# A change to a kernel

A Trainium2 kernel in raw Bass. Each change is traced through the code before it is run; then its result is given, and at the end why.

## The inputs

From the reference program:

~~~python
kernel_name = 'mk_gnn_preln_d4_gnn_r8_98f856'
~~~

The reference program's inputs, by name, type and shape:

~~~text
x: float32 [6250, 256]
src: int32 [100000]
dst: int32 [100000]
edge_type_11: int32 [100000]
L0_gnn_W_l: float32 [256, 256]
L0_gnn_W_r: float32 [256, 256]
L0_gnn_att: float32 [4, 64]
L0_gnn_bias: float32 [256]
L0_gnn_W1: float32 [256, 256]
L0_gnn_b1: float32 [256]
L0_gnn_W2: float32 [256, 256]
L0_gnn_b2: float32 [256]
L0_gnn_gamma1: float32 [256]
L0_gnn_beta1: float32 [256]
L0_gnn_gamma2: float32 [256]
L0_gnn_beta2: float32 [256]
L1_gnn_weight: float32 [256, 256]
L1_gnn_bias: float32 [256]
L1_gnn_alpha: float32 [11, 1]
L2_gnn_W1_msg: float32 [256, 256]
L2_gnn_b1_msg: float32 [256]
L2_gnn_W1_self: float32 [256, 256]
L2_gnn_b1_self: float32 [256]
L2_gnn_W2_msg: float32 [256, 256]
L2_gnn_b2_msg: float32 [256]
L2_gnn_W2_self: float32 [256, 256]
L2_gnn_b2_self: float32 [256]
L3_gnn_W_u: float32 [8, 256]
L3_gnn_b_u: float32 [8]
L3_gnn_W_v: float32 [8, 256]
~~~

## The kernel

This version passes the check below. Parts that the changes do not touch are left out, as marked.

~~~python
from contextlib import ExitStack
import numpy as np
import concourse.bass as bass
from concourse import mybir
F32 = mybir.dt.float32
I32 = mybir.dt.int32
BF16 = mybir.dt.bfloat16
ALU = mybir.AluOpType
ACT = mybir.ActivationFunctionType
AX = mybir.AxisListType
P = 128
N, D, E = (6250, 256, 100000)
NT = -(-N // P)
NP = NT * P
# ... lines 15 to 23 left out
VG = 4
NU = NV // VG
GS = 2 * VG
EG = 4
# ... lines 28 to 31 left out
WT = D + HEADS3
# ... lines 33 to 35 left out
GT = 7
# ... lines 37 to 42 left out
        self.sem, self.base = (sem, 0)
class U:
    def __init__(self, val, c):
        self.val, self.c = (val, c)
class Turn:
    def __init__(self, val, c, total, inside):
        self.val, self.c, self.total, self.inside = val, c, total, inside
    def has(self, lag):
        return self.inside or 0 <= self.c - lag < self.total
    def at(self, lag):
        return U(self.val - lag, self.c - lag)
def turns(eng, total, body, lag, steady=None, written_out=False):
# ... lines 55 to 70 left out
def build(nc, t, out):
    with ExitStack() as top:
        made = {}
        def own(name):
            made[name] = made.get(name, 0) + 1
            return name if made[name] == 1 else f'{name}_{made[name]}'
        def sb(name, shape, dt=F32, ctx=top):
            return ctx.enter_context(nc.sbuf_tensor(own(name), shape, dt))
        def bank(name, ctx):
            return ctx.enter_context(nc.psum_tensor(own(name), [P, 512], F32))
        def sem(name):
            return top.enter_context(nc.semaphore(name))
        A = sb('regionA', [P, NT * 264])
        B = sb('regionB', [P, NT * 266])
        C = sb('regionC', [P, NT * 264])
# ... lines 86 to 95 left out
        A256, B256, C256 = (tiles(A, D), tiles(B, D), tiles(C, D))
        ident = sb('ident', [P, P])
# ... lines 98 to 108 left out
        deg = sb('deg', [P, NT])
# ... lines 110 to 114 left out
        T0, T1, T2, T3 = (dram(f'table{i}', [NP, D]) for i in range(4))
# ... lines 116 to 125 left out
        x_d = dram('x_kept', [NP, D])
# ... lines 127 to 129 left out
        s_st = Count(sem('s_st'))
        s_back = Count(sem('s_back'))
        s_zero = Count(sem('s_zero'))
        s_x = [sem(f's_x{g}') for g in range(GT)]
        own_v, own_a, own_p = (sem(f's_own_{k}') for k in 'vap')
        src_full = [sem(f's_src_full{b}') for b in (0, 1)]
        src_free = [sem(f's_src_free{b}') for b in (0, 1)]
        tr_full = [sem(f's_tr_full{b}') for b in (0, 1)]
        lhs_full = [sem(f's_lhs_full{b}') for b in (0, 1)]
        mid_full = [sem(f's_mid_full{b}') for b in (0, 1)]
        act_full = [sem(f's_act_full{b}') for b in (0, 1)]
        res_full = [sem(f's_res_full{b}') for b in (0, 1)]
# ... lines 142 to 147 left out
        aux_full = [sem(f's_aux_full{b}') for b in (0, 1)]
# ... lines 149 to 153 left out
        s_units = Count(sem('s_units'))
        ring_free = [sem(f's_ring_free{b}') for b in range(RG)]
        hot_ready = [sem(f's_hot_ready{b}') for b in (0, 1)]
        s_add = Count(sem('s_add'))
# ... lines 158 to 164 left out
        def at_tile(view, v):
            return view[:, bass.ds(v, 1), :].rearrange('p a c -> p (a c)')
        def load(sp, dst, src, **kw):
            sp.dma_start(dst, src, **kw).then_inc(s_in.sem, 16)
            s_in.base += 16
        def loaded(eng):
            eng.wait_ge(s_in.sem, s_in.base)
        def phase():
            return nc.Block()
# ... lines 174 to 177 left out
        with ExitStack() as ctx:
# ... lines 179 to 201 left out
            with phase() as block:
# ... lines 203 to 233 left out
                def _(g):
# ... lines 235 to 241 left out
                    g.affine_select(out=ident[:, :], in_=ident[:, :], compare_op=ALU.not_equal, fill=1.0, base=0, pattern=[[-1, P]], channel_multiplier=1).then_inc(own_p, 1)
# ... lines 243 to 253 left out
                def _(v):
                    v.memset(B256[:, NT - 1, :], 0.0).then_inc(own_v, 1)
# ... lines 256 to 313 left out
                    for c in range(SB):
                        n = min(P, ET - c * P)
                        v.wait_ge(tr_full[1], 1)
                        v.sem_inc(tr_full[1], -1)
# ... lines 318 to 362 left out
                    v.sem_inc(lhs_full[0], 1)
                    for c in range(SB):
                        n = min(P, S - c * P)
                        v.wait_ge(tr_full[0], 1)
                        v.sem_inc(tr_full[0], -1)
# ... lines 368 to 375 left out
                def _(te):
                    te.wait_ge(src_full[0], 1)
                    te.sem_inc(src_full[0], -1)
                    for c in range(SB):
# ... lines 380 to 382 left out
                        te.transpose(pss[1][:, 0:P], srowe[:, c, :], ident[:, :])
                        te.transpose(pss[1][0:1, P:2 * P], ntf[:, c:c + 1], ident[:, :])
                        te.transpose(pss[1][0:1, 2 * P:3 * P], pair[:, c:c + 1], ident[:, :]).then_inc(tr_full[1], 1)
                    te.wait_ge(res_free[1], 1)
                    te.sem_inc(res_free[1], -1)
                    te.wait_ge(lhs_full[0], 1)
                    te.sem_inc(lhs_full[0], -1)
                    for c in range(SB):
                        if c:
                            te.wait_ge(res_free[0], 1)
                            te.sem_inc(res_free[0], -1)
                        te.transpose(pss[0][:, 0:P], rrow[:, c, :], ident[:, :])
                        te.transpose(pss[0][:, P:2 * P], srow[:, c, :], ident[:, :])
                        te.transpose(pss[0][:, 2 * P:3 * P], wrow[:, c, :], ident[:, :]).then_inc(tr_full[0], 1)
# ... lines 397 to 405 stand in the diff
                        def _(sp):
                            beside(sp)
                    @block.vector
# ... lines 409 to 417 stand in the diff
                        v.sem_inc(own_v, -1)
                        v.tensor_tensor(qo, me, mo, ALU.subtract).then_inc(own_v, 1)
                        v.wait_ge(own_v, 1)
                        v.sem_inc(own_v, -1)
                        v.tensor_tensor(me, me, mo, ALU.add).then_inc(own_v, 1)
                        v.wait_ge(own_v, 1)
                        v.sem_inc(own_v, -1)
                        v.tensor_tensor(qo, qo, qo, ALU.mult).then_inc(own_v, 1)
                        v.wait_ge(own_v, 1)
# ... lines 427 to 443 left out
                    def _(a):
                        a.wait_ge(ping, 1)
                        a.sem_inc(ping, -1)
                        a.activation(rstd[:, :], rstd[:, :], ACT.Sqrt, bias=eps[:, 0:1]).then_inc(pong, 1)
        def dense_loop(nsrc, ncols, wload, pre, post, mid_bias=False, nrows=0, save=None, beside=None, self_stages=(), gpsimd=None, prepare=None, first_in=None):
            with ExitStack() as ctx:
                W = sb('weights', [P, max(2 * nsrc, 4 if mid_bias else 2), ncols], F32, ctx)
                rows = sb('bias_rows', [P, nrows, D], F32, ctx) if nrows else None
                mb = sb('mid_bias', [P, 2], F32, ctx) if mid_bias else None
                hs = sb('src_tile', [P, 2, nsrc, D], F32, ctx)
                hT = sb('src_tile_T', [P, 2, 2 * nsrc, P], F32, ctx)
                uT = sb('mid_T', [P, 2, 2, P], F32, ctx) if mid_bias else None
                psT = [bank(f'psT{b}', ctx) for b in (0, 1)]
                psO = [bank(f'psO{b}', ctx) for b in (0, 1)]
                psM = [bank(f'psM{b}', ctx) for b in (0, 1)]
                with phase() as block:
                    @block.sync
                    def _(sp):
                        if first_in:
                            first_in(sp)
                        wload(sp, W, rows, mb)
                        sp.wait_ge(s_in.sem, s_in.base)
                        sp.sem_inc(src_full[0], 1)
                        sp.sem_inc(aux_full[0], 1)
                        sp.sem_inc(aux_full[1], 1)
                        if save:
                            for g in range(GT):
                                sp.wait_ge(s_add.sem, 2 + (g + 1) * GT + s_add.base)
                                for table, view in save:
                                    sp.dma_start(table[g * GT * P:(g + 1) * GT * P, :].rearrange('(t p) c -> p t c', p=P), view[:, g * GT:(g + 1) * GT, :]).then_inc(s_st.sem, 16)
                                    s_st.base += 16
                            sp.wait_ge(s_st.sem, s_st.base)
                    @block.scalar
                    def _(a):
                        a.wait_ge(aux_full[1], 1)
                        a.sem_inc(aux_full[1], -1)
                        if beside:
                            beside(a)
                        def fill(u):
# ... lines 483 to 488 left out
                            pre(a, u, hs[:, b]).then_inc(hot_full[b], 1)
                        def copyT(u):
                            b = u.c % 2
                            a.wait_ge(tr_full[b], 1)
                            a.sem_inc(tr_full[b], -1)
                            a.activation(hT[:, b].rearrange('p k n -> p (k n)'), psT[b][:, 0:2 * nsrc * P], ACT.Copy).then_inc(lhs_full[b], 1)
# ... lines 495 to 516 left out
                    def _(te):
# ... lines 518 to 521 left out
                        def trans(u):
                            b = u.c % 2
                            te.wait_ge(hot_full[b], 1)
                            te.sem_inc(hot_full[b], -1)
                            for k in range(2 * nsrc):
                                x = te.transpose(psT[b][:, k * P:(k + 1) * P], hs[:, b, k // 2, k % 2 * P:(k % 2 + 1) * P], ident[:, :])
                            x.then_inc(tr_full[b], 1)
                        def midmm(u):
                            b = u.c % 2
                            te.wait_ge(lhs_full[b], 1)
                            te.sem_inc(lhs_full[b], -1)
# ... lines 533 to 537 left out
                        def mm(u):
                            b = u.c % 2
                            if uT is None:
                                te.wait_ge(lhs_full[b], 1)
                                te.sem_inc(lhs_full[b], -1)
# ... lines 543 to 548 left out
                            te.wait_ge(s_add.sem, u.val + 1 + s_add.base)
# ... lines 550 to 570 left out
                    def _(v):
                        v.wait_ge(aux_full[0], 1)
                        v.sem_inc(aux_full[0], -1)
# ... lines 574 to 593 left out
                        elif self_stages:
                            leak_, sum_, logit_ = self_stages
                            def leak(u):
                                leak_(v, u, rows)
                            def total(u):
                                sum_(v, u, rows)
# ... lines 600 to 615 left out
                        def _(g):
                            gpsimd(g, rows)
                s_add.base += NT + 2
        def ln_pre(view, keep=None):
            def pre(a, u, hs):
                scale, bias = (rstd[:, bass.ds(u.val, 1)], nmr[:, bass.ds(u.val, 1)])
                if keep is not None:
                    a.activation(at_tile(keep, u.val), at_tile(view, u.val), ACT.Relu, bias=bias, scale=scale)
                return a.activation(hs[:, 0, :], at_tile(view, u.val), ACT.Relu, bias=bias, scale=scale)
            return pre
        def bcast_row(ap):
            return ap.rearrange('(a n) -> a n', a=1).partition_broadcast(P).rearrange('q a n -> q (a n)')
        def kchunks(w):
            return w.rearrange('(k p) n -> p k n', p=P)
        def segment_softmax(LG, logits, heads, room, peak=None, beside=None, by_step=False):
            H = 4
# ... lines 632 to 642 left out
            with ExitStack() as ctx:
                carry = sb('carry', [P, SB, 3, H], F32, ctx)
                dstrow = sb('dstrow', [P, SB, P], F32, ctx)
                ps = [bank(f'ps_s{b}', ctx) for b in (0, 1)]
                psE = [bank(f'ps_e{b}', ctx) for b in (0, 1)]
                for h0 in range(0, heads, H):
                    mine = logits[:, :, h0:h0 + H]
                    with phase() as block:
                        @block.sync
                        def _(sp):
                            if h0 == 0:
                                load(sp, dstrow[:, :, :], dst_d.rearrange('p (c e) -> p c e', e=P))
                                if by_step:
                                    load(sp, valid, step_d.rearrange('p (c e) -> p c e', e=P))
                                    load(sp, etcol, et_d, allow_slow_non_contiguous=True)
                                loaded(sp)
                                sp.sem_inc(aux_full[0], 1)
# ... lines 660 to 716 left out
                        def _(v):
# ... lines 718 to 836 left out
                            for c in range(SB):
# ... lines 838 to 840 left out
                                v.tensor_copy(carry[:, c, :, :], ps[b][:, 0:3 * H].rearrange('p (k h) -> p k h', h=H)).then_inc(own_v, 1)
# ... lines 842 to 863 left out
                            for c in range(SB):
# ... lines 865 to 867 left out
                                v.tensor_copy(mine[:, c * P:(c + 1) * P, :], ps[b][:, 0:512].rearrange('p (h s) -> p s h', s=P)).then_inc(own_v, 1)
# ... lines 869 to 888 left out
                        def _(a):
                            if beside:
                                beside(a)
                            for h in range(H):
                                a.wait_ge(ping, 1)
                                a.sem_inc(ping, -1)
                                x = a.activation(RL[:, h], RL[:, h], ACT.Exp)
                            x.then_inc(hot_full[0], 1)
# ... lines 897 to 902 left out
        def add_visits(v, u, regs, acc, ps, width, nbank):
            nt = of_visits(v, node_of, u.val * VG, regs, NT - 1)
            for j in range(VG):
                v.wait_ge(step_full, 1)
                v.sem_inc(step_full, -1)
                v.wait_ge(s_add.sem, u.val * VG + (j + nbank) + s_add.base)
                dst_ = at_tile(acc, nt[j])
                v.tensor_tensor(dst_, dst_, ps[(u.c * VG + j) % nbank][:, 0:width], ALU.add).then_inc(s_add.sem, 1)
# ... lines 911 to 915 left out
        def s_add_start(v, nbank):
            v.sem_inc(s_add.sem, nbank)
        def landed_groups(sp, s_rows, used, unused, ring, behind, by, top, keep=None, kept=None):
# ... lines 919 to 941 left out
        def gather(g, table, rows_of, s_rows, ring, per, free, idx):
            wide = 2 * per
            steps = ET // wide
            def bring(u):
                at = u.c % ring * wide
                g.tensor_copy(idx[:, at:at + wide], gidx[:, bass.ds(u.val * wide, wide)]).then_inc(own_p, 1)
# ... lines 948 to 956 left out
            for t_ in turns(g, steps, ring, 1):
# ... lines 958 to 965 left out
        def plain_pass(name, table, room, acc, acc_flat, weighted, fold=None, own=None):
            NB, HB, LATE = (12, 4, 3)
            s_rows = plain_rows
            with ExitStack() as ctx:
                G = part(room, 0, [RG * EG, D])
                idx = sb('gather_rows', [P, 2 * RG * EG], I32, ctx)
                hot = sb('hot', [P, HB, GS, P], F32, ctx)
                wgt = sb('step_weights', [P, S], F32, ctx) if weighted else None
                banks = [bank(f'ps_p{i}', ctx) for i in range(NB // 2)]
                ps = [banks[i // 2][:, i % 2 * D:(i % 2 + 1) * D] for i in range(NB)]
                if fold:
                    parts = part(fold[1], 0, [2, CHAINS + 1, D])
# ... lines 978 to 984 stand in the diff
                    psW = bank('ps_own', ctx)
                def beside(u):
                    return u.c % 2 == 0 and (not isinstance(u.val, int) or u.val // 2 < NT)
                with phase() as block:
                    @block.sync
                    def _(sp):
                        if weighted:
                            load(sp, wgt[:, :], wgt_d)
                        if fold:
                            for b in (0, 1):
# ... lines 995 to 1001 stand in the diff
                            sp.sem_inc(aux_full[1], 1)
                        landed_groups(sp, s_rows, s_units, 0, RG, RG - 2, units_by, NU)
                    @block.scalar
                    def _(a):
                        def sums_in(u):
                            b = u.c // 2 % 2
                            if beside(u):
                                a.wait_ge(src_free[b], 1)
                                a.sem_inc(src_free[b], -1)
                                a.dma_start(parts[:, b, 0:CHAINS, :], scat.rearrange('(k n) c -> n k c', k=CHAINS)[bass.ds(u.val * (P // 2), P), :, :]).then_inc(s_load[b].sem, 16)
                        def own_fill(u):
                            if beside(u):
                                a.activation(h_tile[:, :], at_tile(own[0], u.val // 2), ACT.Copy).then_inc(mid_full[0], 1)
                        def own_copyT(u):
                            if beside(u):
                                a.wait_ge(tr_full[0], 1)
                                a.sem_inc(tr_full[0], -1)
                                a.activation(hT[:, :, :].rearrange('p k n -> p (k n)'), psH[:, 0:2 * P], ACT.Copy).then_inc(lhs_full[0], 1)
                        if own:
                            for t_ in turns(a, NU, 2, 1, steady=2 * (NT - 1), written_out=True):
# ... lines 1022 to 1025 left out
                        if fold:
                            for t_ in turns(a, 2 * NT, 4, 0, written_out=True):
                                sums_in(t_.at(0))
                    @block.gpsimd
                    def _(g):
                        gather(g, table, lambda k: G[:, k, :], s_rows, RG, EG, ring_free, idx)
                    @block.tensor
                    def _(te):
                        slots, groups = registers(te, f'slot_{name}', VG), registers(te, f'group_{name}', 1)
                        def multiply(u):
                            b = u.c % HB
                            slot = of_visits(te, slot_of, u.val * VG, slots, 2 * RG - 1)
                            last_group, = of_visits(te, group_of, u.val * VG + (VG - 1), groups, NEG)
                            te.wait_ge(hot_full[b], 1)
                            te.sem_inc(hot_full[b], -1)
# ... lines 1041 to 1048 stand in the diff
                                te.wait_ge(mid_full[0], 1)
                                te.sem_inc(mid_full[0], -1)
                                for k in (0, 1):
                                    x = te.transpose(psH[:, k * P:(k + 1) * P], h_tile[:, k * P:(k + 1) * P], ident[:, :])
                                x.then_inc(tr_full[0], 1)
                        def own_mm(u):
                            if beside(u):
                                te.wait_ge(lhs_full[0], 1)
                                te.sem_inc(lhs_full[0], -1)
                                for k in (0, 1):
                                    x = te.matmul(psW[:, 0:D], hT[:, k, :], W[:, k, :], start=k == 0, stop=k == 1)
                                x.then_inc(res_full[0], 1)
                        if own:
                            te.wait_ge(aux_full[1], 1)
                            te.sem_inc(aux_full[1], -1)
                            for t_ in turns(te, NU, 4, 1, steady=2 * (NT - 1), written_out=True):
# ... lines 1065 to 1069 left out
                        else:
                            if weighted:
                                te.wait_ge(aux_full[1], 1)
                                te.sem_inc(aux_full[1], -1)
# ... lines 1074 to 1076 left out
                    def _(v):
                        regs = registers(v, f'nt_{name}', VG)
                        if weighted or fold or own:
                            v.wait_ge(aux_full[0], 1)
                            v.sem_inc(aux_full[0], -1)
                        if fold:
                            s_add_start(v, NB)
                        else:
                            zero_acc(v, acc_flat, NB)
                        def hots(u):
                            b = u.c % HB
                            if weighted:
                                for j in range(GS):
                                    x = weighted_one_hot(v, hot[:, b, j, :], u.val * GS + j, wgt)
                            else:
                                for j in range(GS):
                                    x = one_hot(v, hot[:, b, j, :], u.val * GS + j)
                            x.then_inc(hot_full[b], 1)
                        def adds(u):
                            nt = of_visits(v, node_of, u.val * VG, regs, NT - 1)
                            v.wait_ge(s_units.sem, u.val + 1 + s_units.base)
                            for j in range(VG):
                                v.wait_ge(s_add.sem, u.val * VG + (j + NB) + s_add.base)
                                x = at_tile(acc, nt[j])
                                v.tensor_tensor(x, x, ps[(u.c * VG + j) % NB], ALU.add).then_inc(s_add.sem, 1)
                        def own_out(u):
# ... lines 1103 to 1109 stand in the diff
                                v.wait_ge(s_load[b].sem, u.val // 4 * 16 + 16 + s_load[b].base)
                                v.tensor_reduce(total, parts[:, b].rearrange('p k c -> p c k'), AX.X, ALU.add).then_inc(own_v, 1)
                        def fold_add(u):
                            if beside(u):
                                v.wait_ge(own_v, 1)
                                v.sem_inc(own_v, -1)
                                v.sem_inc(src_free[u.c // 2 % 2], 1)
                                v.wait_ge(s_add.sem, max(0, u.val + 1 - LATE) * VG + NB + s_add.base)
                                x = at_tile(acc, u.val // 2)
                                v.tensor_tensor(x, x, total, ALU.add).then_inc(own_v, 1)
                                v.wait_ge(own_v, 1)
                                v.sem_inc(own_v, -1)
                        if fold:
                            for b in (0, 1):
                                v.sem_inc(src_free[b], 1)
                            for t_ in turns(v, NU, 4, LATE, steady=2 * (NT - 1), written_out=True):
# ... lines 1126 to 1154 left out
        def attention_fetch0(LG, attc, room):
            G = part(room, 0, [RG0 * EG, D])
# ... lines 1157 to 1160 left out
            with ExitStack() as ctx:
# ... lines 1162 to 1167 left out
                with phase() as block:
                    @block.sync
                    def _(sp):
                        sp.wait_ge(ping, 1)
                        sp.sem_inc(ping, -1)
                        for h in range(HEADS0):
                            load(sp, attc[h % 2 * 64:h % 2 * 64 + 64, h // 2, h:h + 1], t['L0_gnn_att'][h:h + 1, :].rearrange('a c -> c a'), allow_slow_non_contiguous=True)
                        loaded(sp)
                        sp.sem_inc(pong, 1)
                        def keep(u, b):
                            sp.dma_start(Eb[bass.ds(u.val * 2, 2), :, :].rearrange('a p c -> p a c'), G[:, b * EG:(b + 1) * EG, :].rearrange('p (a k) c -> p a (k c)', k=2)).then_inc(s_keep[b].sem, 16)
                        def kept(u, b):
                            sp.wait_ge(s_keep[b].sem, (u.val - b) // RG0 * 16 + 16 + s_keep[b].base)
                        landed_groups(sp, s_rows, s_used, 0, RG0, RG0 // 2, visits_by, NV, keep, kept)
                    @block.gpsimd
                    def _(g):
                        gather(g, T0, lambda k: G[:, k, :], s_rows, RG0, EG, ring_free, idx)
                    @block.scalar
                    def _(a):
                        def rows_in(u):
# ... lines 1188 to 1192 left out
                            a.dma_start(rows_by[:, b, :], rrow_d[bass.ds(u.val * 2, GS), :].rearrange('(a q) e -> a (q e)', a=1).partition_broadcast(P).rearrange('p a e -> p (a e)')).then_inc(s_row_in[b], 16)
                        def copyF(u):
# ... lines 1195 to 1197 left out
                            a.activation(featT[:, b].rearrange('p k n -> p (k n)'), psF[b][:, :], ACT.Copy).then_inc(act_full[b], 1)
# ... lines 1199 to 1204 left out
                    def _(te):
# ... lines 1206 to 1226 left out
                        def logit(u):
# ... lines 1228 to 1237 left out
                            if u.c % VG == VG - 1:
                                x.then_inc(aux_full[gb], 1)
# ... lines 1240 to 1251 left out
                    def _(v):
# ... lines 1253 to 1274 left out
                        def feats(u):
# ... lines 1276 to 1279 left out
                            slot = v.snap(slots[u.c % VG], min_val=0, max_val=2 * RG0 - 1)
# ... lines 1281 to 1285 left out
                        def leak(u):
                            b = u.c % 2
                            v.wait_ge(own_v, 1)
                            v.sem_inc(own_v, -1)
                            v.sem_inc(s_used.sem, 1)
                            v.scalar_tensor_tensor(out=feat[:, b, :], in0=feat[:, b, :], scalar=0.2, in1=feat[:, b, :], op0=ALU.mult, op1=ALU.max).then_inc(src_full[b], 1)
# ... lines 1292 to 1317 left out
        LB = 3
        s_back_in = [sem(f's_back_in{b}') for b in range(LB)]
        back_free = [sem(f's_back_free{b}') for b in range(LB)]
        def attention_sum(name, LG, heads, head_major, extras, count, acc, acc_flat, room):
            NB = 4
# ... lines 1323 to 1325 left out
            hot = part(room, LB * GS * D + 2 * GS * width, [2, GS, P])
            with ExitStack() as ctx:
                minus = sb('minus_rel', [P, S], F32, ctx)
                ps = [bank(f'ps_p{i}', ctx) for i in range(NB)]
                with phase() as block:
                    @block.sync
                    def _(sp):
                        pairs = registers(sp, f'pair_in_{name}', VG)
                        def back(u):
                            b = u.c % LB
                            pair = of_visits(sp, pair_of, u.val * VG, pairs, PAIRS - 1)
                            sp.wait_ge(back_free[b], 1)
                            sp.sem_inc(back_free[b], -1)
                            for j in range(VG):
                                sp.dma_start(GL[:, b, j, :], Eb[bass.ds(pair[j], 1), :, :].rearrange('a p c -> p (a c)')).then_inc(s_back_in[b], 16)
                        for t_ in turns(sp, NU, LB, 0):
                            back(t_.at(0))
# ... lines 1343 to 1431 left out
        def grp(view, u, n=GT):
            return view[:, bass.ds(u.val * n, n), :]
        def column_norm(Y, gamma, beta, finish, scale_, gb, beside=None):
            with ExitStack() as ctx:
# ... lines 1436 to 1440 left out
                with phase() as block:
                    @block.sync
                    def _(sp):
                        load(sp, gb[:, 0, :], bcast_row(gamma))
                        load(sp, gb[:, 1, :], bcast_row(beta))
                        if beside:
                            beside(sp)
                        sp.wait_ge(s_in.sem, s_in.base)
                        sp.sem_inc(aux_full[0], 1)
                    @block.gpsimd
                    def _(g):
                        g.memset(ones[:, 0, :], 1.0).then_inc(own_p, 1)
                        g.wait_ge(own_p, 1)
                        g.sem_inc(own_p, -1)
                        g.affine_select(out=ones[:, 1, :], in_=ones[:, 0, :], compare_op=ALU.is_ge, fill=0.0, base=TAIL - 1, pattern=[[0, P]], channel_multiplier=-1).then_inc(own_p, 1)
                        g.wait_ge(own_p, 1)
                        g.sem_inc(own_p, -1)
                        g.sem_inc(hot_full[0], 1)
                    def sums(te, rhs_of, ps, before=None):
# ... lines 1460 to 1554 left out
        def scatter_pass(SUP, room, table):
            Q = 4
            NQ = S // Q
            RB = 4
# ... lines 1559 to 1564 left out
            hot, same, srow, pairs = (take([2 * Q, P]) for _ in range(4))
            sums = take([RB, Q, D])
# ... lines 1567 to 1580 left out
                    def _(sp):
                        load(sp, source, srccol_d)
                        load(sp, wgt[:, :], wgt_d)
                        loaded(sp)
                        sp.sem_inc(aux_full[1], 1)
                        for g in range(GT):
                            sp.dma_start(table[g * GT * P:(g + 1) * GT * P, :].rearrange('(t p) c -> p t c', p=P), SUP[:, g * GT:(g + 1) * GT, :]).then_inc(s_st.sem, 16)
                            s_st.base += 16
                        def rows_in(u):
                            b = u.c % 2
                            sp.wait_ge(src_free[b], 1)
                            sp.sem_inc(src_free[b], -1)
                            sp.dma_start(srow[:, b * Q:(b + 1) * Q, :].rearrange('p q e -> p (q e)'), srcrow_d[bass.ds(u.val * Q, Q), :].rearrange('(a q) e -> a (q e)', a=1).partition_broadcast(P).rearrange('p a e -> p (a e)')).then_inc(s_load[b].sem, 16)
                        for t_ in turns(sp, NQ, 2, 0):
                            rows_in(t_.at(0))
                        sp.wait_ge(s_st.sem, s_st.base)
# ... lines 1597 to 1744 left out
        def attention_in_blocks(LG, SV, acc, acc_flat, ring_room, work_room):
            H = HEADS3
# ... lines 1747 to 1752 left out
            NB = 4
            LB2 = 2
            width = D + H
            G = part(ring_room, 0, [R3 * GS, WT])
            at = R3 * GS * WT
            def take(shape):
                nonlocal at
                view = part(ring_room, at, shape)
# ... lines 1761 to 1769 left out
            hot = part(work_room, LB2 * GS * D + 2 * GS * width, [2, GS, P])
# ... lines 1771 to 1787 left out
            with ExitStack() as ctx:
# ... lines 1789 to 1806 left out
                psT = [bank(f'psT3{b}', ctx) for b in (0, 1)]
                ps = [bank(f'ps_p{i}', ctx) for i in range(NB)]
                with phase() as block:
# ... lines 1810 to 1846 left out
                    def _(g):
                        g.memset(ones8[:, :], 1.0).then_inc(own_p, 1)
                        g.wait_ge(own_p, 1)
                        g.sem_inc(own_p, -1)
                        g.sem_inc(idx_full[0], 1)
                        gather(g, T4, lambda k: G[:, k, :], s_rows, R3, GS, free3, idx)
# ... lines 1853 to 1981 left out
                    def _(v):
# ... lines 1983 to 2117 left out
                        def settle(c):
                            v.wait_ge(weights_ready, 2 * c + 2)
                            if c:
# ... lines 2121 to 2126 left out
                                sums = at_tile(acc, node).rearrange('p (k h) -> p k h', h=H)
# ... lines 2128 to 2219 left out
        with ExitStack() as L0:
# ... lines 2221 to 2226 left out
            ACCB = tiles(B, WB)
            attention_sum('a0', LG, HEADS0, True, [(PK, HEADS0 + 1)], 1, ACCB, B[:, 0:NT * WB], A)
            with ExitStack() as ctx:
                xl = part(A, 0, [GT, D])
                sm = [sb(f'small{k}', [P, GT, HEADS0], F32, ctx) for k in range(4)]
                with phase() as block:
                    @block.sync
                    def _(sp):
                        def group(u):
                            sp.wait_ge(src_free[0], 1)
                            sp.sem_inc(src_free[0], -1)
                            sp.dma_start(xl[:, :, :], T0[bass.ds(u.val * (GT * P), GT * P), :].rearrange('(t p) c -> p t c', p=P)).then_inc(s_load[0].sem, 16)
                        for t_ in turns(sp, GT, GT, 0):
                            group(t_.at(0))
                        sp.wait_ge(s_zero.sem, s_zero.base)
                    @block.scalar
                    def _(a):
                        def exps(u):
                            a.wait_ge(src_full[0], 1)
                            a.sem_inc(src_full[0], -1)
                            a.activation(sm[0][:, :, :], sm[0][:, :, :], ACT.Exp).then_inc(own_a, 1)
                            a.wait_ge(own_a, 1)
                            a.sem_inc(own_a, -1)
                            a.activation(sm[1][:, :, :], sm[1][:, :, :], ACT.Exp).then_inc(src_full[1], 1)
                        for t_ in turns(a, GT, GT, 0):
                            exps(t_.at(0))
                    @block.vector
                    def _(v):
                        v.sem_inc(src_free[0], 1)
                        def join(u):
                            acc = ACCB[:, bass.ds(u.val * GT, GT), :]
# ... lines 2258 to 2322 left out
        def reload(sp):
            sp.dma_start(B256[:, 0:NT - 1, :], t['x'][0:(NT - 1) * P, :].rearrange('(t p) c -> p t c', p=P)).then_inc(s_back.sem, 16)
            sp.dma_start(B256[0:TAIL, NT - 1, :], t['x'][(NT - 1) * P:N, :]).then_inc(s_back.sem, 16)
# ... lines 2326 to 2338 left out
        def post_ffn(v, u, ps, rows):
            y = at_tile(C256, u.val)
            v.tensor_tensor(y, y, ps[:, 0:D], ALU.add).then_inc(own_v, 1)
# ... lines 2342 to 2350 left out
        dense_loop(1, D, w_ffn, copy_pre, post_ffn, mid_bias=True, nrows=1, prepare=(norm_mult, norm_shift))
# ... lines 2352 to 2362 left out
            def w(sp, W, rows, mb):
                load(sp, W[:, 0:2, :], kchunks(t[name]))
# ... lines 2365 to 2367 left out
        dense_loop(1, D, w_one('L1_gnn_weight'), ln_pre(B256), post_support)
        scatter_pass(A256, C, T1)
        plain_pass('l1', T1, C, B256, None, True, fold=(t['L1_gnn_bias'], A))
        def put_away(sp):
            for g in range(GT):
                sp.dma_start(x_d[g * GT * P:(g + 1) * GT * P, :].rearrange('(t p) c -> p t c', p=P), B256[:, g * GT:(g + 1) * GT, :]).then_inc(s_st.sem, 16)
                s_st.base += 16
        def bring_back(sp):
            for g in range(GT):
                sp.dma_start(B256[:, g * GT:(g + 1) * GT, :], x_d[g * GT * P:(g + 1) * GT * P, :].rearrange('(t p) c -> p t c', p=P)).then_inc(s_x[g], 16)
        ln_stats(B256, put_away)
        with phase() as block:
            @block.scalar
            def _(a):
                def norm(u):
                    x = a.activation(at_tile(A256, u.val), at_tile(B256, u.val), ACT.Relu, bias=nmr[:, bass.ds(u.val, 1)], scale=rstd[:, bass.ds(u.val, 1)])
                    if u.c % GT == GT - 1:
                        x.then_inc(res_full[0], 1)
                for t_ in turns(a, NT, GT, 0):
                    norm(t_.at(0))
            @block.sync
            def _(sp):
                for g in range(GT):
                    sp.wait_ge(res_full[0], 1)
                    sp.sem_inc(res_full[0], -1)
# ... lines 2393 to 2433 stand in the diff
            SV = sb('dst_scores', [P, NT, HEADS3], F32, L3)
            def w_uv(sp, W, rows, mb):
                load(sp, W[:, 0:2, 0:2 * HEADS3], kchunks(t['W_uv']))
                load(sp, rows[:, 0, 0:HEADS3], bcast_row(t['L3_gnn_b_u']))
            def pre_uv(a, u, hs):
                scale, bias = (rstd[:, bass.ds(u.val, 1)], nmr[:, bass.ds(u.val, 1)])
                a.activation(H4[:, bass.ds(u.val, 1), 0:D].rearrange('p a c -> p (a c)'), at_tile(B256, u.val), ACT.Relu, bias=bias, scale=scale)
                return a.activation(hs[:, 0, :], at_tile(B256, u.val), ACT.Relu, bias=bias, scale=scale)
            def post_uv(v, u, ps, rows):
                v.tensor_tensor(H4[:, bass.ds(u.val, 1), D:WT].rearrange('p a c -> p (a c)'), ps[:, 0:HEADS3], rows[:, 0, 0:HEADS3], ALU.add)
                return v.tensor_copy(at_tile(SV, u.val), ps[:, HEADS3:2 * HEADS3])
            dense_loop(1, 2 * HEADS3, w_uv, pre_uv, post_uv, nrows=1, save=[(T4, H4)])
            ACC3 = tiles(C, WT)
            attention_in_blocks(LG3, SV, ACC3, C[:, 0:NT * WT], B, A)
            with ExitStack() as ctx:
                rd = sb('denominators', [P, GT, HEADS3], F32, ctx)
                with phase() as block:
                    @block.vector
                    def _(v):
                        def final(u):
                            acc = ACC3[:, bass.ds(u.val * GT, GT), :]
                            v.tensor_scalar(rd[:, :, :], acc[:, :, D:WT], 0.5, None, ALU.max).then_inc(own_v, 1)
# ... lines 2456 to 2465 left out
                            v.wait_ge(s_x[u.val], 32)
                            v.tensor_tensor(x, x, acc[:, :, 0:D], ALU.add).then_inc(own_v, 1)
# ... lines 2468 to 2473 left out
                    def _(sp):
                        bring_back(sp)
                        for g in range(GT - 1):
                            sp.wait_ge(res_full[0], 1)
                            sp.sem_inc(res_full[0], -1)
                            sp.dma_start(out[g * GT * P:(g + 1) * GT * P, :].rearrange('(t p) c -> p t c', p=P), B256[:, g * GT:(g + 1) * GT, :]).then_inc(s_st.sem, 16)
                        sp.wait_ge(res_full[0], 1)
                        sp.sem_inc(res_full[0], -1)
                        g = GT - 1
                        sp.dma_start(out[g * GT * P:(NT - 1) * P, :].rearrange('(t p) c -> p t c', p=P), B256[:, g * GT:NT - 1, :]).then_inc(s_st.sem, 16)
                        sp.dma_start(out[(NT - 1) * P:N, :], B256[0:TAIL, NT - 1, :]).then_inc(s_st.sem, 16)
                        s_st.base += 16 * (GT + 1)
                        sp.wait_ge(s_st.sem, s_st.base)
# ... lines 2487 to 2512 left out
~~~

## The check

Each version is built for the chip and then run in the instruction-level simulator with its race detector on. The run must end, and the outputs must be finite and agree with the reference within bounds. A version can fail by a data race, a semaphore race, a deadlock, NaN or inf, wrong values, a read of memory that it has not written, or a refusal by the build. The simulator fills memory that was never written with NaN and refuses most reads of bytes that still belong to an earlier tile.

## Change 1, to the kernel above

~~~diff
--- before.py
+++ after.py
@@ -397,9 +397,9 @@
                     te.wait_ge(res_free[0], 1)
                     te.sem_inc(res_free[0], -1)
             s_in.base = base_in + 32
-        def ln_stats(view, beside=None):
+        def ln_stats(view, beside=None, parts_of=None):
             with ExitStack() as ctx:
-                st = sb('ln_parts', [P, NT, 6], F32, ctx)
+                st = parts_of if parts_of is not None else sb('ln_parts', [P, NT, 6], F32, ctx)
                 with phase() as block:
                     if beside:
                         @block.sync
@@ -409,9 +409,10 @@
                     def _(v):
                         def stats(u):
                             v.bn_stats(st[:, bass.ds(u.val, 1), :].rearrange('p a c -> p (a c)'), at_tile(view, u.val))
-                        for t_ in turns(v, NT, GT, 0):
-                            stats(t_.at(0))
-                        v.drain()
+                        if parts_of is None:
+                            for t_ in turns(v, NT, GT, 0):
+                                stats(t_.at(0))
+                            v.drain()
                         me, qe, mo, qo = (st[:, :, k] for k in (1, 2, 4, 5))
                         v.tensor_tensor(qe, qe, qo, ALU.add).then_inc(own_v, 1)
                         v.wait_ge(own_v, 1)
@@ -978,7 +979,7 @@
                     total = part(fold[1], 2 * (CHAINS + 1) * D, [D])
                 if own:
                     W = sb('own_weights', [P, 2, D], F32, ctx)
-                    ownb = sb('own_bias', [P, D], F32, ctx)
+                    ownb = sb('own_bias', [P, 2, D], F32, ctx)
                     h_tile = sb('own_tile', [P, D], F32, ctx)
                     hT = sb('own_T', [P, 2, P], F32, ctx)
                     psH = bank('ps_own_T', ctx)
@@ -995,7 +996,8 @@
                                 load(sp, parts[:, b, CHAINS, :], bcast_row(fold[0]))
                         if own:
                             load(sp, W[:, :, :], kchunks(t[own[1]]))
-                            load(sp, ownb[:, :], bcast_row(t[own[2]]))
+                            load(sp, ownb[:, 0, :], bcast_row(t[own[2]]))
+                            load(sp, ownb[:, 1, :], bcast_row(t[own[3]]))
                         if weighted or fold or own:
                             loaded(sp)
                             sp.sem_inc(aux_full[0], 1)
@@ -1041,8 +1043,13 @@
                             te.wait_ge(s_add.sem, (u.val + 1) * VG + s_add.base)
                             te.wait_ge(s_landed.sem, (last_group & 255) + s_landed.base)
                             for j in range(VG):
-                                for k in (0, 1):
-                                    x = te.matmul(ps[(u.c * VG + j) % NB], hot[:, b, 2 * j + k, :], at_tile(G, slot[j] * 2 + k), start=k == 0, stop=k == 1)
+                                if own:
+                                    for c in (0, 1):
+                                        for k in (0, 1):
+                                            x = te.matmul(ps[(u.c * VG + j) % NB][:, c * P:(c + 1) * P], at_tile(G, slot[j] * 2 + k)[:, c * P:(c + 1) * P], hot[:, b, 2 * j + k, :], start=k == 0, stop=k == 1)
+                                else:
+                                    for k in (0, 1):
+                                        x = te.matmul(ps[(u.c * VG + j) % NB], hot[:, b, 2 * j + k, :], at_tile(G, slot[j] * 2 + k), start=k == 0, stop=k == 1)
                             x.then_inc(s_units.sem, 1)
                         def own_trans(u):
                             if beside(u):
@@ -1103,7 +1110,11 @@
                             if beside(u):
                                 v.wait_ge(res_full[0], 1)
                                 v.sem_inc(res_full[0], -1)
-                                v.tensor_tensor(at_tile(own[0], u.val // 2), psW[:, 0:D], ownb[:, :], ALU.add)
+                                y = at_tile(own[0], u.val // 2)
+                                v.tensor_tensor(y, psW[:, 0:D], ownb[:, 0, :], ALU.add).then_inc(own_v, 1)
+                                v.wait_ge(own_v, 1)
+                                v.sem_inc(own_v, -1)
+                                v.scalar_tensor_tensor(out=y, in0=ownb[:, 1, :], scalar=deg[:, bass.ds(u.val // 2, 1)], in1=y, op0=ALU.mult, op1=ALU.add)
                         def fold_sum(u):
                             b = u.c // 2 % 2
                             if beside(u):
@@ -2393,41 +2404,92 @@
                     sp.dma_start(T2[g * GT * P:(g + 1) * GT * P, :].rearrange('(t p) c -> p t c', p=P), A256[:, g * GT:(g + 1) * GT, :]).then_inc(s_st.sem, 16)
                     s_st.base += 16
                 sp.wait_ge(s_st.sem, s_st.base)
-        plain_pass('l2a', T2, B, C256, C[:, 0:NT * D], False, own=(A256, 'L2_gnn_W1_self', 'L2_gnn_b1_self'))
-        def conv_weights(k):
-            def w(sp, W, rows, mb):
-                load(sp, W[:, 0:2, :], kchunks(t[f'L2_gnn_W{k}_msg']))
-                load(sp, rows[:, 0, :], bcast_row(t[f'L2_gnn_b{k}_msg']))
-            return w
-        def sums_pre(acc):
-            def pre(a, u, hs):
-                return a.activation(hs[:, 0, :], at_tile(acc, u.val), ACT.Copy)
-            return pre
-        def post_conv1(v, u, ps, rows):
-            y = at_tile(A256, u.val)
-            dg = deg[:, bass.ds(u.val, 1)]
-            v.tensor_tensor(y, y, ps[:, 0:D], ALU.add).then_inc(own_v, 1)
-            v.wait_ge(own_v, 1)
-            v.sem_inc(own_v, -1)
-            v.scalar_tensor_tensor(out=y, in0=rows[:, 0, :], scalar=dg, in1=y, op0=ALU.mult, op1=ALU.add).then_inc(own_v, 1)
-            v.wait_ge(own_v, 1)
-            v.sem_inc(own_v, -1)
-            return v.scalar_tensor_tensor(out=y, in0=y, scalar=0.1, in1=y, op0=ALU.mult, op1=ALU.max)
-        dense_loop(1, D, conv_weights(1), sums_pre(C256), post_conv1, nrows=1, save=[(T3, A256)])
-        plain_pass('l2b', T3, B, C256, C[:, 0:NT * D], False, own=(A256, 'L2_gnn_W2_self', 'L2_gnn_b2_self'))
-        def post_conv2(v, u, ps, rows):
-            x, y = at_tile(B256, u.val), at_tile(A256, u.val)
-            v.scalar_tensor_tensor(out=y, in0=rows[:, 0, :], scalar=deg[:, bass.ds(u.val, 1)], in1=y, op0=ALU.mult, op1=ALU.add).then_inc(own_v, 1)
-            v.wait_ge(own_v, 1)
-            v.sem_inc(own_v, -1)
-            v.tensor_tensor(y, y, ps[:, 0:D], ALU.add).then_inc(own_v, 1)
-            v.wait_ge(own_v, 1)
-            v.sem_inc(own_v, -1)
-            if u.val % GT == 0:
-                v.wait_ge(s_x[u.val // GT], 16)
-            return v.tensor_tensor(x, x, y, ALU.add)
-        dense_loop(1, D, conv_weights(2), sums_pre(C256), post_conv2, nrows=1, first_in=bring_back)
-        ln_stats(B256, put_away)
+        plain_pass('l2a', T2, B, C256, C[:, 0:NT * D], False, own=(A256, 'L2_gnn_W1_self', 'L2_gnn_b1_self', 'L2_gnn_b1_msg'))
+        def conv_dense(weights, sums, program, after):
+            DEEP = 8
+            with ExitStack() as ctx:
+                W = sb('message_weights', [P, 2, D], F32, ctx)
+                banks = [bank(f'ps_c{i}', ctx) for i in range(DEEP // 2)]
+                ps = [banks[i // 2][:, i % 2 * D:(i % 2 + 1) * D] for i in range(DEEP)]
+                with phase() as block:
+                    @block.sync
+                    def _(sp):
+                        load(sp, W[:, :, :], kchunks(t[weights]))
+                        loaded(sp)
+                        sp.sem_inc(aux_full[0], 1)
+                        after(sp, DEEP)
+                    @block.tensor
+                    def _(te):
+                        te.wait_ge(aux_full[0], 1)
+                        te.sem_inc(aux_full[0], -1)
+                        for i in range(NT):
+                            if i >= DEEP:
+                                te.wait_ge(s_add.sem, i + 1 + s_add.base)
+                            for k in (0, 1):
+                                x = te.matmul(ps[i % DEEP], sums[:, i, k * P:(k + 1) * P], W[:, k, :], start=k == 0, stop=k == 1)
+                            x.then_inc(s_units.sem, 1)
+                    @block.vector
+                    def _(v):
+                        s_add_start(v, DEEP)
+                        program(v, ps, DEEP)
+            s_add.base += NT + DEEP
+            s_units.base += NT
+        def conv1(v, ps, deep):
+            def total(i):
+                v.wait_ge(s_units.sem, i + 1 + s_units.base)
+                v.tensor_tensor(A256[:, i, :], A256[:, i, :], ps[i % deep], ALU.add).then_inc(own_v, 1)
+            def leak(i):
+                y = A256[:, i, :]
+                v.wait_ge(own_v, 1)
+                v.sem_inc(own_v, -1)
+                v.scalar_tensor_tensor(out=y, in0=y, scalar=0.1, in1=y, op0=ALU.mult, op1=ALU.max).then_inc(s_add.sem, 1)
+            for i in range(NT + 1):
+                if i < NT:
+                    total(i)
+                if i >= 1:
+                    leak(i - 1)
+        def save_conv1(sp, deep):
+            for g in range(GT):
+                sp.wait_ge(s_add.sem, deep + (g + 1) * GT + s_add.base)
+                sp.dma_start(T3[g * GT * P:(g + 1) * GT * P, :].rearrange('(t p) c -> p t c', p=P), A256[:, g * GT:(g + 1) * GT, :]).then_inc(s_st.sem, 16)
+                s_st.base += 16
+            sp.wait_ge(s_st.sem, s_st.base)
+        conv_dense('L2_gnn_W1_msg', C256, conv1, save_conv1)
+        plain_pass('l2b', T3, B, C256, C[:, 0:NT * D], False, own=(A256, 'L2_gnn_W2_self', 'L2_gnn_b2_self', 'L2_gnn_b2_msg'))
+        with ExitStack() as ctx:
+            st2 = sb('conv_ln_parts', [P, NT, 6], F32, ctx)
+            def conv2(v, ps, deep):
+                def total(i):
+                    v.wait_ge(s_units.sem, i + 1 + s_units.base)
+                    v.tensor_tensor(A256[:, i, :], A256[:, i, :], ps[i % deep], ALU.add).then_inc(s_add.sem, 1)
+                def residual(i):
+                    v.wait_ge(s_add.sem, deep + i + 1 + s_add.base)
+                    if i % GT == 0:
+                        v.wait_ge(s_x[i // GT], 16)
+                    v.tensor_tensor(B256[:, i, :], B256[:, i, :], A256[:, i, :], ALU.add).then_inc(own_v, 1)
+                def stats(i):
+                    v.wait_ge(own_v, 1)
+                    v.sem_inc(own_v, -1)
+                    v.bn_stats(st2[:, i, :], B256[:, i, :])
+                    if i % GT == GT - 1:
+                        v.sem_inc(res_full[0], 1)
+                for i in range(NT + 2):
+                    if i < NT:
+                        total(i)
+                    if 1 <= i <= NT:
+                        residual(i - 1)
+                    if i >= 2:
+                        stats(i - 2)
+                v.drain()
+            def rows_conv2(sp, deep):
+                bring_back(sp)
+                for g in range(GT):
+                    sp.wait_ge(res_full[0], 1)
+                    sp.sem_inc(res_full[0], -1)
+                    sp.dma_start(x_d[g * GT * P:(g + 1) * GT * P, :].rearrange('(t p) c -> p t c', p=P), B256[:, g * GT:(g + 1) * GT, :]).then_inc(s_st.sem, 16)
+                    s_st.base += 16
+            conv_dense('L2_gnn_W2_msg', C256, conv2, rows_conv2)
+            ln_stats(B256, None, st2)
         H4 = tiles(A, WT)
         with ExitStack() as L3:
             LG3 = sb('logits3', [P, ET, HEADS3], F32, L3)
~~~

### Trace

1. The diff, in order.
 - `ln_stats` gains `parts_of`: the caller's statistics tile replaces `ln_parts`, and the stats loop and `v.drain()` are skipped.
 - `plain_pass`, `own`: `ownb` becomes [P, 2, D], with a second `load` of `t[own[3]]`.
 - `multiply`, `own`: operands are swapped, with two column halves per visit.
 - `own_out`: a two-step add on `own_v`, using `deg`.
 - Both `dense_loop` calls for the convs become `conv_dense`: W in SBUF, 4 banks as 8 half-bank slots, semaphores `s_units`, `s_add`, `s_st`, `aux_full[0]`.
 - `conv1`/`save_conv1` write A256 and T3. `conv2`/`rows_conv2` write A256, B256, `st2` and x_d, using `s_x` and `res_full[0]`. `ln_stats(B256, None, st2)` follows.

2. Does the swapped matmul give what the later one needs? `te.matmul(ps[...][:, c*P:(c+1)*P], at_tile(G, ...)[:, c*P:(c+1)*P], hot[...])` computes lhsT.T @ rhs, so the output is [128 features of half c, 128 nodes]. Tile i of C256 therefore holds at column k*128+n the sum of feature k*128+p for node n. `conv_dense` takes `sums[:, i, k*P:(k+1)*P]` as lhsT (feature, node) against `W[:, k, :]`, giving [node, 256] summed over k = 0, 1. The layout agrees, and zeroing and adding over 256 columns do not depend on it.

3. Does the second `start` destroy a partial sum? The order is c=0: k=0, k=1; then c=1: k=0, k=1. The Trainium skill (PSUM) says `first_mm` clears the written bits of the whole 2 KiB bank on the written quadrants, not the data. When c=1 starts, the c=0 group has had both matmuls, so nothing still accumulates into its cleared columns. The other half-bank slot belongs to j-1 or j+1, which is finished or not begun. The values stand.

4. Banks inside `plain_pass`: six for `ps`, one `psH`, one `psW`, so 8 of 8. VG=4 half-bank slots make exactly two banks per unit, and `x.then_inc(s_units.sem, 1)` follows all four visits. TE at unit u waits for `(u.val + 1) * VG`; with 12 preset credits this means the adds of unit u-3 are done. Unit 3 reuses slots 0..3 only after all four adds of unit 0. Vector and TE thus stay on different banks.

5. `own_out`: the first add increments `own_v`, and the wait and decrement precede the second instruction, which reads y. Both halves of `ownb` are loaded before `loaded(sp)` and `aux_full[0]`, which the vector engine waits on. `own_fill` reads the same tile of A256, but `res_full[0]` comes after its transpose and matmul. The bias term deg*b_msg is the one that the removed post functions added.

6. `conv1` counts: `total(0)` and `total(1)` raise `own_v` before `leak(0)` waits for 1 and takes 1. Only vector instructions raise it here, and the Trainium skill (PSUM) calls the VectorE queue strict FIFO, so the first increment is `total(0)`'s. At the last trip i=49 only `leak(48)` runs and `own_v` ends at 0. `s_add` gets 8 + 49 = 57, matching `NT + DEEP`; `s_units` gets 49, matching `NT`.
   `save_conv1` waits 8+7 for g=0 and 8+49 for g=6, both reached.

7. Deadlock in `conv_dense`? TE at i=8 waits for `s_add` >= 9, i.e. `leak(0)`, which needs `s_units` >= 2 for the preceding `total(1)`; eight tiles are issued without a wait. At i=48 it waits for 49, i.e. leak of tile 40. No cycle.

8. Do TE and vector ever meet in one bank in `conv_dense`? `ps = [banks[i // 2][:, i % 2 * D:(i % 2 + 1) * D] ...]` puts tiles 0 and 1 in bank 0 (columns 0..255 and 256..511), tiles 2 and 3 in bank 1.
   TE raises `s_units` after each single tile: `x.then_inc(s_units.sem, 1)` sits inside `for i in range(NT)`. After tile 0 the count is 1, so `v.wait_ge(s_units.sem, i + 1 + s_units.base)` lets `total(0)` read bank 0, columns 0..255. TE has no wait at i=1, since `if i >= DEEP` is false, and it writes bank 0, columns 256..511.
   No semaphore orders these two accesses. Both cover 128 partitions, hence all four quadrants.

9. Does a later line separate them? At i=8 the wait for 9 requires only tile 0's `leak`. TE then writes bank 0 while `total(1)` was issued before `leak(0)` on the same engine, so that read is over. At i=9 TE writes the upper half of bank 0 after `leak(1)`, but tile 8 in the lower half is already published by `s_units` = 9, and `total(8)` may be reading it. The even/odd pair meets again, as at 46/47. `total` of every even tile stands against TE's next odd tile.
   The Trainium skill (PSUM) says a TensorE write and a VectorE read in one bank and quadrant collide even at disjoint columns, and tells authors to guard by bank × quadrant. Here the guard is by half bank.

10. `conv2` has the same `conv_dense` program, so it has these pairs too. Otherwise: `total(i)` raises `s_add`, `residual(i)` waits for 8+i+1, and `stats(i)` waits on `own_v`. At i=6, `res_full[0]` goes up after `residual(6)` finished, so the x_d store reads finished rows. x_d group g is rewritten after `residual` waited for `s_x[g]` >= 16, so its own reload has ended. `s_x` reaches 32 with the final reload, as the final phase expects.
   `st2` is written for tiles 0..48 before `v.drain()`, and `ln_stats` reads it in the next phase. The x_d stores are waited for by `sp.wait_ge(s_st.sem, s_st.base)` in the following `dense_loop`'s `save`, before B becomes a ring.

11. Weighing. Algebra, semaphore totals and DMA ordering close. The open fault is step 8: at the first pair of tiles, TE writes the upper half of bank 0 while the vector engine is free to read the lower half. TE has seven further tiles to run without a wait and the vector engine is waiting on tile 0, so the overlap is to be expected at once. The forecast is an unordered PSUM bank conflict in the first `conv_dense`; the doubt is whether the detector judges by bank or only by bytes.

Verdict before the run: it fails with a data race (chance of passing: 25 in 100).

### Result

The version was refused by the build.

~~~text
AssertionError: a register-held lhsT / LDWEIGHTS address is not supported with float32 operands
  line 2407, in build: plain_pass('l2a', T2, B, C256, C[:, 0:NT * D], False, own=(A256, 'L2_gnn_W1_self', 'L2_gnn_b1_self', 'L2_gnn_b1_msg'))
  line 1034, in plain_pass: @block.tensor
  line 1073, in _: multiply(t_.at(1))
  line 1049, in multiply: x = te.matmul(ps[(u.c * VG + j) % NB][:, c * P:(c + 1) * P], at_tile(G, slot[j] * 2 + k)[:, c * P:(c + 1) * P], hot[:, b, 2 * j + k, :], start=k == 0, stop=k == 1)
~~~

## Trying a fix

The message refuses a float32 `lhsT` at a register-held address, in the `te.matmul` under `own`. There `at_tile(G, slot[j] * 2 + k)` is `lhsT`, and `slot` comes from `of_visits` registers. Change 1 swapped the operands; the old order had `hot[:, b, ...]`, with a Python `b`, as `lhsT`, and G as `rhs`. The ring slot is known only at run time, so the old order has to return there, which makes C256 node by feature again. `conv_dense` must then supply the feature-major `lhsT`: transpose each statically addressed tile, copy it to SBUF on ScalarE, multiply. Staging G instead would burden every visit. Steps 8 and 9 hold: two tiles share a result bank, which also collides, so each result slot becomes a whole bank.

~~~diff
--- before.py
+++ after.py
@@ -1044,11 +1044,6 @@
                             te.wait_ge(s_landed.sem, (last_group & 255) + s_landed.base)
                             for j in range(VG):
-                                if own:
-                                    for c in (0, 1):
-                                        for k in (0, 1):
-                                            x = te.matmul(ps[(u.c * VG + j) % NB][:, c * P:(c + 1) * P], at_tile(G, slot[j] * 2 + k)[:, c * P:(c + 1) * P], hot[:, b, 2 * j + k, :], start=k == 0, stop=k == 1)
-                                else:
-                                    for k in (0, 1):
-                                        x = te.matmul(ps[(u.c * VG + j) % NB], hot[:, b, 2 * j + k, :], at_tile(G, slot[j] * 2 + k), start=k == 0, stop=k == 1)
+                                for k in (0, 1):
+                                    x = te.matmul(ps[(u.c * VG + j) % NB], hot[:, b, 2 * j + k, :], at_tile(G, slot[j] * 2 + k), start=k == 0, stop=k == 1)
                             x.then_inc(s_units.sem, 1)
                         def own_trans(u):
@@ -2407,9 +2402,11 @@
         plain_pass('l2a', T2, B, C256, C[:, 0:NT * D], False, own=(A256, 'L2_gnn_W1_self', 'L2_gnn_b1_self', 'L2_gnn_b1_msg'))
         def conv_dense(weights, sums, program, after):
-            DEEP = 8
+            DEEP = 4
             with ExitStack() as ctx:
                 W = sb('message_weights', [P, 2, D], F32, ctx)
-                banks = [bank(f'ps_c{i}', ctx) for i in range(DEEP // 2)]
-                ps = [banks[i // 2][:, i % 2 * D:(i % 2 + 1) * D] for i in range(DEEP)]
+                hT = sb('sums_T', [P, 2, 2, P], F32, ctx)
+                psT = [bank(f'ps_ct{b}', ctx) for b in (0, 1)]
+                banks = [bank(f'ps_c{i}', ctx) for i in range(DEEP)]
+                ps = [banks[i][:, 0:D] for i in range(DEEP)]
                 with phase() as block:
                     @block.sync
@@ -2419,14 +2416,34 @@
                         sp.sem_inc(aux_full[0], 1)
                         after(sp, DEEP)
+                    @block.scalar
+                    def _(a):
+                        for i in range(NT):
+                            b = i % 2
+                            a.wait_ge(tr_full[b], 1)
+                            a.sem_inc(tr_full[b], -1)
+                            a.activation(hT[:, b].rearrange('p k n -> p (k n)'), psT[b][:, 0:2 * P], ACT.Copy).then_inc(lhs_full[b], 1)
                     @block.tensor
                     def _(te):
                         te.wait_ge(aux_full[0], 1)
                         te.sem_inc(aux_full[0], -1)
-                        for i in range(NT):
+                        def trans(i):
+                            b = i % 2
+                            for k in (0, 1):
+                                x = te.transpose(psT[b][:, k * P:(k + 1) * P], sums[:, i, k * P:(k + 1) * P], ident[:, :])
+                            x.then_inc(tr_full[b], 1)
+                        def mm(i):
+                            b = i % 2
+                            te.wait_ge(lhs_full[b], 1)
+                            te.sem_inc(lhs_full[b], -1)
                             if i >= DEEP:
                                 te.wait_ge(s_add.sem, i + 1 + s_add.base)
                             for k in (0, 1):
-                                x = te.matmul(ps[i % DEEP], sums[:, i, k * P:(k + 1) * P], W[:, k, :], start=k == 0, stop=k == 1)
+                                x = te.matmul(ps[i % DEEP], hT[:, b, k, :], W[:, k, :], start=k == 0, stop=k == 1)
                             x.then_inc(s_units.sem, 1)
+                        for i in range(NT + 1):
+                            if i < NT:
+                                trans(i)
+                            if i >= 1:
+                                mm(i - 1)
                     @block.vector
                     def _(v):
~~~

Every `lhsT` now has a static address. `mm(i - 2)` precedes `trans(i)` on TensorE, so both the transpose bank and the `hT` half are free when reused. Result bank reuse waits for the add four tiles back; `s_add` still gains `NT + DEEP`. Six banks and 2 KiB more SBUF should fit. The risks are faults that the build refusal hid, such as `own_v` in `conv1` or in left-out lines of `plain_pass`, and semaphores not at zero on entry. Chance of passing: 80 in 100.

The patched version passed the check.

The pass confirms that the static `lhsT` clears the refusal and that the new transpose chain agrees with the check; the patched version was not run on a chip. The patch cures the fault. It gives up the feature-major sums that spared `conv_dense` a transpose, and goes from eight result slots to four. The whole-bank hunk was never run alone, so it is not shown that the check needed it.

## Why change 1 failed

The rule that decides the case is the one that the build's message states: with float32 operands, a stationary operand may not have its address in a register. `G` is float32 because it is a view of `B`, which `sb` makes with its default F32. Before the change the same register-indexed view of `G` was the moving operand, which the build accepted, and the stationary `hot` had an address fixed at build time.

On a chip. The build refuses this version, so no program exists and nothing reaches a chip.

The trace in hindsight. Step 2 went wrong. It quoted `at_tile(G, ...)[:, c*P:(c+1)*P]` as lhsT and tested only layout and algebra. That a run-time slot index and float32 may meet in the stationary operand was assumed. The printed code shows both facts: `bass.ds(v, 1)` in `at_tile`, and F32 as the default of `sb`. The message gives the rule that joins them.

Step 8's half-bank overlap did follow from the code and the Trainium skill's PSUM page, yet the build refused the program first, so no run shows whether the detector reports it. The patched version does not have it: `ps = [banks[i][:, 0:D] for i in range(DEEP)]` gives each of the four slots its own bank, and `te.wait_ge(s_add.sem, i + 1 + s_add.base)` guards reuse.

Step 11 was wrong to leave step 8 as the only open fault, and the verdict of a data race was wrong with it: neither weighed the build check that comes before any run.

To carry over. When a change swaps matmul operands, check whether the new stationary operand has a register-held address and is float32: the build refuses that pair, though the same view was accepted as the moving operand in the passing kernel.
